# A change to a kernel

A Trainium2 kernel in Tile for eight cores. Each change is traced through the code before it is run; then its result is given, and at the end why.

## The inputs

From the reference program:

~~~python
kernel_name = 'mk_seq_preln_d1_jaxref_r8_e4fd31'
_drawn_inputs = setup_float32
def setup_float32(seed: int=0):
    np.random.seed(seed)
    _w = jnp.asarray
    def _L0_attn_setup():
        import jax, jax.numpy as jnp
        import numpy as np
        HIDDEN = 256
        NUM_HEADS = 16
        HEAD_DIM = 128
        WINDOW = 128
        ROPE_THETA = 10000.0
        B, L = (1, 512)
        def _apply_rotary(x, cos, sin):
            d2 = x.shape[-1] // 2
            x1, x2 = (x[..., :d2], x[..., d2:])
            return jnp.concatenate([x1 * cos - x2 * sin, x2 * cos + x1 * sin], axis=-1)
        key = jax.random.key(0)
        k0, k1, k2, k3, k4 = jax.random.split(key, 5)
        s = 1.0 / np.sqrt(HIDDEN)
        return {'hidden_states': jax.random.normal(k0, (B, L, HIDDEN), dtype=jnp.float32), 'wq': jax.random.normal(k1, (HIDDEN, NUM_HEADS * HEAD_DIM), dtype=jnp.float32) * s, 'wk': jax.random.normal(k2, (HIDDEN, NUM_HEADS * HEAD_DIM), dtype=jnp.float32) * s, 'wv': jax.random.normal(k3, (HIDDEN, NUM_HEADS * HEAD_DIM), dtype=jnp.float32) * s, 'wo': jax.random.normal(k4, (NUM_HEADS * HEAD_DIM, HIDDEN), dtype=jnp.float32) * s}
    _L0_attn_in = _L0_attn_setup()
    def _L0_ffn_setup():
        import jax, jax.numpy as jnp
        import numpy as np
        EPS = 1e-08
        def _bit_quant(w):
            scale = jnp.maximum(jnp.mean(jnp.abs(w)), EPS)
            w_ternary = jnp.clip(jnp.round(w / scale), -1.0, 1.0)
            return w + jax.lax.stop_gradient(w_ternary - w)
        key = jax.random.key(0)
        k = jax.random.split(key, 5)
        emb, dff = (256, 1024)
        B, S = (4, 256)
        x = jax.random.normal(k[0], (B, S, emb), dtype=jnp.float32)
        w1 = jax.random.normal(k[1], (dff, emb), dtype=jnp.float32) * 0.02
        b1 = jax.random.normal(k[2], (dff,), dtype=jnp.float32) * 0.02
        w2 = jax.random.normal(k[3], (emb, dff), dtype=jnp.float32) * 0.02
        b2 = jax.random.normal(k[4], (emb,), dtype=jnp.float32) * 0.02
        return {'x': x, 'w1': w1, 'b1': b1, 'w2': w2, 'b2': b2}
    _L0_ffn_in = _L0_ffn_setup()
    _d = {'L0_attn_hidden_states': _L0_attn_in['hidden_states'], 'L0_attn_wq': _L0_attn_in['wq'], 'L0_attn_wk': _L0_attn_in['wk'], 'L0_attn_wv': _L0_attn_in['wv'], 'L0_attn_wo': _L0_attn_in['wo'], 'L0_ffn_w1': _L0_ffn_in['w1'], 'L0_ffn_b1': _L0_ffn_in['b1'], 'L0_ffn_w2': _L0_ffn_in['w2'], 'L0_ffn_b2': _L0_ffn_in['b2']}
    _x0 = _d['L0_attn_hidden_states']
    _d['L0_attn_hidden_states'] = jax.random.normal(jax.random.fold_in(jax.random.key(0), 1), (1, 1024, 256), dtype=_x0.dtype)
    del _x0
    return _d
def setup_float32(seed=0):
    import zlib
    import numpy as np
    out = dict(_drawn_inputs(seed))
    spreads = {}
    factors = {'L0_ffn_b1': 42.62, 'L0_ffn_b2': 64.0}
    for name, (base, spread) in spreads.items():
        noise = np.random.default_rng([zlib.crc32(name.encode()), seed]).standard_normal(out[name].shape)
        drawn = base * np.exp(spread * noise) if base else spread * noise
        out[name] = jnp.asarray(drawn.astype(out[name].dtype))
    for name, factor in factors.items():
        out[name] = (out[name] * factor).astype(out[name].dtype)
    return out
def setup_inputs():
    return {k: jnp.asarray(v).astype(jnp.bfloat16) for k, v in setup_float32(0).items()}
~~~

## The kernel

This version passes the check below.

~~~python
import numpy as np
import ml_dtypes
import concourse.bass as bass
from concourse import mybir
from concourse.libnrt import (
    PhysicalAddress,
    get_dma_mask_from_physical,
    logical_to_physical_core_id,
)
BF = mybir.dt.bfloat16
F32 = mybir.dt.float32
ALU = mybir.AluOpType
ACT = mybir.ActivationFunctionType
AX = mybir.AxisListType
ET = mybir.EngineType
EPS = 1e-5
NEG = -1e30
SCALE = 128 ** -0.5
ALL = ("core_a", "core_b", "hbm")
def input_shard_spec():
    return {
        "L0_attn_wq": (None, "hbm"),
        "L0_attn_wk": (None, "hbm"),
        "L0_attn_wv": (None, "hbm"),
        "L0_attn_wo": ("hbm", None),
        "L0_ffn_w1": (ALL, None),
        "L0_ffn_w2": (None, ALL),
    }
def _tables():
    inv = 1.0 / 10000.0 ** (np.arange(0, 128, 2, dtype=np.float64) / 128)
    f = inv[:, None] * np.arange(384, dtype=np.float64)[None, :]
    t = np.stack([np.cos(f), np.sin(f)], axis=1)
    return np.concatenate([t, t], axis=0).astype(ml_dtypes.bfloat16)
def _masks():
    q = np.arange(128)[:, None]
    k = np.arange(128)[None, :]
    prev = np.where(k > q, 0.0, NEG)
    diag = np.where(k <= q, 0.0, NEG)
    return np.concatenate([prev, diag], axis=1).astype(ml_dtypes.bfloat16)
def _flags():
    f = np.zeros((8, 128, 4), np.float32)
    f[2:, :, 0] = 1.0
    f[:2, :, 1] = NEG
    f[0::2, :, 2] = 1.0
    f[1::2, :, 3] = 1.0
    return f
def _sel():
    return np.repeat(np.eye(8), 128, axis=1).astype(ml_dtypes.bfloat16)
def kernel(tc, ins, outs):
    nc = tc.nc
    x = ins["L0_attn_hidden_states"]
    wq, wk, wv, wo = (ins["L0_attn_" + n] for n in ("wq", "wk", "wv", "wo"))
    w1, b1, w2, b2 = (ins["L0_ffn_" + n] for n in ("w1", "b1", "w2", "b2"))
    out = outs[0]
    cs_d = nc.inline_tensor(_tables(), "rope_table")
    mk_d = nc.inline_tensor(_masks(), "mask_table")
    fl_d = nc.inline_tensor(_flags(), "flag_table")
    id_d = nc.inline_tensor(np.eye(128, dtype=ml_dtypes.bfloat16), "ident_table")
    se_d = nc.inline_tensor(_sel(), "sel_table")
    from contextlib import ExitStack
    with ExitStack() as es:
        cp = es.enter_context(tc.tile_pool(name="const", bufs=1))
        wp = es.enter_context(tc.tile_pool(name="work", bufs=3))
        sp = es.enter_context(tc.tile_pool(name="small", bufs=8))
        pp = es.enter_context(tc.tile_pool(name="psum", bufs=1, space=bass.MemoryType.PSUM))
        def ps_tile(name, shape=(128, 512), dt=F32, tag="mm", bufs=3):
            return pp.tile(list(shape), dt, name=name, tag=tag, bufs=bufs)
        wf_sb = cp.tile([128, 2, 256], BF, name="wf_sb")
        nc.scalar.dma_start(out=wf_sb[:, 0, :], in_=w1[:, :])
        nc.scalar.dma_start(
            out=wf_sb[:, 1, :].rearrange("p (t f) -> p t f", t=2), in_=w2.rearrange("(t p) f -> p t f", p=128)
        )
        pid = nc.sync.partition_id()
        g = pid // 2
        xt = cp.tile([128, 3, 256], BF, name="xt")
        xr = x.rearrange("b (t p) d -> p (b t) d", p=128)
        own0 = nc.sync.snap(g * 2)
        hal0 = nc.sync.snap(g * 7 // 4)
        nc.sync.dma_start(out=xt[:, 1:3, :], in_=xr[:, bass.ds(own0, 2), :])
        nc.sync.dma_start(out=xt[:, 0:1, :], in_=xr[:, bass.ds(hal0, 1), :])
        flag = cp.tile([128, 4], F32, name="flag")
        nc.sync.dma_start(out=flag[:], in_=fl_d[bass.ds(pid, 1), :, :].rearrange("a p c -> p (a c)"))
        ident = cp.tile([128, 128], BF, name="ident")
        nc.sync.dma_start(out=ident[:], in_=id_d[:])
        cs = cp.tile([128, 3, 640], BF, name="cs")
        mask1 = cp.tile([128, 256], BF, name="mask1")
        wqp = cp.tile([128, 2, 2, 2, 4, 64], BF, name="wqp")
        wkp = cp.tile([128, 2, 2, 2, 4, 64], BF, name="wkp")
        wv_sb = cp.tile([128, 2, 2, 512], BF, name="wv_sb")
        def load_perm(dst, src, n, e):
            v = src.rearrange("(k p) (n h a c) -> k n a p h c", p=128, n=2, a=2, c=64)
            for a in range(2):
                for k in range(2):
                    e.dma_start(out=dst[:, n, k, a], in_=v[k, n, a])
        def load_v(n, e):
            e.dma_start(
                out=wv_sb[:, n], in_=wv.rearrange("(k p) n -> p k n", p=128)[:, :, n * 512:(n + 1) * 512]
            )
        load_perm(wqp, wq, 0, nc.sync)
        load_perm(wkp, wk, 0, nc.sync)
        nc.sync.dma_start(out=cs[:, 0:2, 0:384], in_=cs_d[:])
        nc.sync.dma_start(out=mask1[:], in_=mk_d[:])
        load_v(0, nc.sync)
        load_perm(wqp, wq, 1, nc.sync)
        load_perm(wkp, wk, 1, nc.sync)
        load_v(1, nc.sync)
        wo_sb = cp.tile([128, 8, 256], BF, name="wo_sb")
        nc.sync.dma_start(out=wo_sb[:], in_=wo.rearrange("(h p) d -> p h d", p=128))
        xo = cp.tile([128, 256], BF, name="xo")
        nc.sync.dma_start(out=xo[:].unsqueeze(1), in_=xr[:, bass.ds(pid, 1), :])
        b1_sb = cp.tile([8, 128], BF, name="b1_sb")
        nc.sync.dma_start(out=b1_sb[:], in_=b1.rearrange("(t p) -> t p", p=128))
        b2_sb = cp.tile([1, 256], BF, name="b2_sb")
        nc.sync.dma_start(out=b2_sb[:], in_=b2.rearrange("(o d) -> o d", o=1))
        sel = cp.tile([8, 1024], BF, name="sel")
        nc.sync.dma_start(out=sel[:], in_=se_d[:])
        wsum = cp.tile([128, 2], F32, name="wsum")
        wsplit = cp.tile([128, 3, 2], BF, name="wsplit")
        wsum_r = cp.tile([128, 8, 6], BF, name="wsum_r")
        fsend = cp.tile([128, 512], BF, name="fsend")
        fT = cp.tile([128, 8, 512], BF, name="fT")
        ysend = cp.tile([128, 512], BF, name="ysend")
        yrecv = cp.tile([128, 256], BF, name="yrecv")
        zsend = cp.tile([128, 256], BF, name="zsend")
        gath = [cp.tile([128, 4, 256], BF, name="gath%d" % t) for t in range(2)]
        dum = cp.tile([128, 512], BF, name="dum")
        nc.vector.memset(dum[:], 0.0)
        nc.vector.memset(gath[0][:], 0.0)
        nc.vector.memset(gath[1][:], 0.0)
        ones = cp.tile([128, 128], BF, name="ones")
        nc.vector.memset(ones[:], 1.0)
        one1 = cp.tile([1, 128], BF, name="one1")
        nc.vector.memset(one1[:], 1.0)
        mhalf = cp.tile([128, 3], F32, name="mhalf")
        nc.vector.memset(mhalf[:], -0.5)
        epsc = cp.tile([128, 1], F32, name="epsc")
        nc.vector.memset(epsc[:], EPS)
        scr = cp.tile([128, 1], F32, name="scr")
        nc.vector.memset(scr[:], 0.0)
        cc = es.enter_context(
            tc.collective(
                replica_groups=[list(range(8))],
                shared_outs=[wsum_r[:], fT[:], yrecv[:], gath[0][:], gath[1][:]],
                sems=5,
            )
        )
        s_w, s_f, s_y, s_z0, s_z1 = cc.sems
        def route(arm, r):
            me = int(arm) % 128
            rank = arm.logical % 8
            dst = logical_to_physical_core_id(arm.logical - rank + r, arm.node_id_4)
            pa = PhysicalAddress.from_phys(dst, node_id=arm.node_id_4)
            return dict(pid=pa.pnc, routing_id=pa.rid, dma_engine_mask=get_dma_mask_from_physical(me, dst))
        es.enter_context(tc.manual_schedule(engines={ET.PE, ET.Activation, ET.DVE, ET.Pool}))
        def warm(n, src, tag):
            wps = ps_tile("wps", tag=tag, bufs=1)
            for _ in range(n):
                nc.tensor.matmul(wps[:], dum[:, 0:128], src, start=True, stop=True)
        nc.scalar.activation(out=scr[:], in_=mhalf[:, 0:1], func=ACT.Sqrt, scale=-1.0)
        warm(15, dum[:], "s0")
        junk = cp.tile([128, 256], BF, name="junk")
        for i in range(2):
            nc.scalar.activation(out=junk[:], in_=wf_sb[:, i, :], func=ACT.Abs, accum_out=wsum[:, i:i + 1])
        rest = cp.tile([128, 2], F32, name="rest")
        def send_sums():
            for t in range(3):
                cur = wsum if t == 0 else rest
                nc.gpsimd.tensor_copy(out=wsplit[:, t, :], in_=cur[:])
                if t < 2:
                    nc.gpsimd.tensor_tensor(out=rest[:], in0=cur[:], in1=wsplit[:, t, :], op=ALU.subtract)
            cc.remote_dma_broadcast_einops(
                wsum_r[:], wsplit[:].rearrange("p a b -> p (a b)"), remote_sem=s_w, repeat="R p f -> S p R f"
            )
        def layernorm(src, order, xn, use_sqrt, hook=None):
            nt = len(order)
            st = sp.tile([128, nt, 6], F32, name="bnst")
            mv = sp.tile([128, nt, 2], F32, name="bnmv")
            rs = sp.tile([128, nt], F32, name="rstd")
            for t in order:
                nc.vector.bn_stats(out=st[:, t, :], in_=src[:, t, :])
            for t in order:
                nc.vector.bn_aggr(out=mv[:, t, :], in_=st[:, t, :])
            if use_sqrt:
                sd = sp.tile([128, nt], F32, name="sd")
                nc.scalar.activation(out=sd[:], in_=mv[:, :, 1], func=ACT.Sqrt, bias=epsc[:])
                if hook is not None:
                    hook()
                nc.vector.reciprocal(out=rs[:], in_=sd[:])
                nc.scalar.activation(out=scr[:], in_=sd[:, 0:1], func=ACT.Exp, scale=0.0)
            else:
                ve = sp.tile([128, nt], F32, name="vare")
                nc.vector.tensor_scalar(out=ve[:], in0=mv[:, :, 1], scalar1=EPS, scalar2=None, op0=ALU.add)
                nc.gpsimd.tensor_tensor(out=rs[:], in0=ve[:], in1=mhalf[:, 0:nt], op=ALU.pow)
            for t in order:
                nc.vector.tensor_scalar(
                    out=xn[:, t, :], in0=src[:, t, :], scalar1=mv[:, t, 0:1], scalar2=rs[:, t:t + 1],
                    op0=ALU.subtract, op1=ALU.mult,
                )
        xn = cp.tile([128, 3, 256], BF, name="xn")
        layernorm(xt, (1, 2, 0), xn, True, send_sums)
        xnT = cp.tile([128, 2, 384], BF, name="xnT")
        for t in (1, 2, 0):
            ps = ps_tile("tp", (128, 2, 128), BF)
            for k in range(2):
                nc.tensor.transpose(ps[:, k, :], xn[:, t, k * 128:(k + 1) * 128], ident[:])
            if t == 2:
                nc.scalar.copy(out=xnT[:, :, t * 128:(t + 1) * 128], in_=ps[:])
            else:
                nc.vector.tensor_copy(out=xnT[:, :, t * 128:(t + 1) * 128], in_=ps[:])
        dsel = cp.tile([128, 2, 128], BF, name="dsel")
        mask0 = cp.tile([128, 256], BF, name="mask0")
        def tables():
            nc.gpsimd.tensor_copy(out=cs[:, 0:2, 384:640], in_=cs[:, 0:2, 128:384])
            nc.vector.tensor_scalar(out=cs[:, 2, 0:384], in0=cs[:, 1, 0:384], scalar1=-1.0, scalar2=None, op0=ALU.mult)
            nc.vector.tensor_scalar(out=cs[:, 2, 384:640], in0=cs[:, 1, 128:384], scalar1=-1.0, scalar2=None, op0=ALU.mult)
            nc.gpsimd.tensor_copy(out=mask0[:, 128:256], in_=mask1[:, 128:256])
            nc.gpsimd.tensor_scalar(
                out=mask0[:, 0:128], in0=mask1[:, 0:128], scalar1=flag[:, 1:2], scalar2=None, op0=ALU.add
            )
            for t in range(2):
                nc.gpsimd.tensor_scalar(
                    out=dsel[:, t, :], in0=ident[:], scalar1=flag[:, 2 + t:3 + t], scalar2=None, op0=ALU.mult
                )
        v_sb = cp.tile([128, 3, 1024], BF, name="v_sb")
        oT = cp.tile([128, 8, 256], BF, name="oT")
        y_ps = ps_tile("y_ps", (128, 2, 256), tag="y", bufs=1)
        V = {}
        def v_mm(n, t):
            ps = ps_tile("vps")
            V[n, t] = ps
            for k in range(2):
                nc.tensor.matmul(
                    ps[:], xnT[:, k, t * 128:(t + 1) * 128], wv_sb[:, n, k], start=(k == 0), stop=(k == 1)
                )
        def v_ev(n, t):
            nc.scalar.copy(out=v_sb[:, t, n * 512:(n + 1) * 512], in_=V[n, t][:])
        QK, PQ, PK = {}, {}, {}
        def w_of(wp_, hp, k, ab):
            return wp_[:, hp // 2, k, ab, (hp % 2) * 2:(hp % 2) * 2 + 2, :].rearrange("p h c -> p (h c)")
        def q_mm(hp):
            QK[hp] = wp.tile([128, 2, 640], BF, name="qk")
            PQ[hp] = ps_tile("psq", (128, 2, 256))
            for ab in range(2):
                for k in range(2):
                    nc.tensor.matmul(
                        PQ[hp][:, ab, :], w_of(wqp, hp, k, ab), xnT[:, k, 128:384], start=(k == 0), stop=(k == 1)
                    )
        def q_ev(hp):
            nc.scalar.copy(out=QK[hp][:, :, 384:640], in_=PQ[hp][:])
        def k_mm(hp, ab):
            PK[hp, ab] = ps_tile("psk", (128, 384))
            for k in range(2):
                nc.tensor.matmul(
                    PK[hp, ab][:], w_of(wkp, hp, k, ab), xnT[:, k, :], start=(k == 0), stop=(k == 1)
                )
        def k_ev(hp, ab, on_dve=False):
            (nc.vector.tensor_copy if on_dve else nc.scalar.copy)(out=QK[hp][:, ab, 0:384], in_=PK[hp, ab][:])
        T1, T2, QR = {}, {}, {}
        def rope_t1(hp):
            T1[hp] = wp.tile([128, 2, 640], BF, name="t1", bufs=2)
            nc.vector.tensor_tensor(
                out=T1[hp][:], in0=QK[hp][:], in1=cs[:, 0:1, :].broadcast_to([128, 2, 640]), op=ALU.mult
            )
        def rope_t2(hp, e):
            T2[hp] = wp.tile([128, 2, 640], BF, name="t2", bufs=2)
            e.tensor_tensor(out=T2[hp][:, 1, :], in0=QK[hp][:, 0, :], in1=cs[:, 1, :], op=ALU.mult)
            e.tensor_tensor(out=T2[hp][:, 0, :], in0=QK[hp][:, 1, :], in1=cs[:, 2, :], op=ALU.mult)
        def rope_add(hp):
            QR[hp] = wp.tile([128, 2, 640], BF, name="qr", bufs=2)
            nc.vector.tensor_tensor(out=QR[hp][:], in0=T1[hp][:], in1=T2[hp][:], op=ALU.add)
        S, SM, NM, P, PN = {}, {}, {}, {}, {}
        def s_mm(hp):
            qr = QR[hp]
            for hh in range(2):
                st = ps_tile("s_ps%d" % hh, (128, 2, 256), tag="s%d" % hh, bufs=1)
                for j in range(2):
                    S[2 * hp + hh, j] = st[:, j, :]
            for j in range(2):
                for ab in range(2):
                    for hh in range(2):
                        b = hh * 64
                        nc.tensor.matmul(
                            S[2 * hp + hh, j], qr[b:b + 64, ab, 384 + j * 128:512 + j * 128],
                            qr[b:b + 64, ab, j * 128:j * 128 + 256], start=(ab == 0), stop=(ab == 1),
                        )
        def row_max(h, j):
            sm = wp.tile([128, 256], F32, name="sm", bufs=6)
            nm = sp.tile([128, 1], F32, name="nm")
            nc.vector.tensor_tensor_reduce(
                out=sm[:], in0=S[h, j], in1=(mask0 if j == 0 else mask1)[:], scale=-SCALE, scalar=3e38,
                op0=ALU.add, op1=ALU.min, accum_out=nm[:],
            )
            SM[h, j], NM[h, j] = sm, nm
        def exp(h, j):
            if j == 0:
                P[h] = wp.tile([128, 2, 256], BF, name="p", bufs=4), sp.tile([128, 2], F32, name="l")
            p, l = P[h]
            nc.scalar.activation(
                out=p[:, j, :], in_=SM[h, j][:], func=ACT.Exp, bias=NM[h, j][:], scale=-1.0, accum_out=l[:, j:j + 1]
            )
        def norm(h):
            p, l = P[h]
            rl = sp.tile([128, 2], F32, name="rl")
            nc.vector.reciprocal(out=rl[:], in_=l[:])
            pn = wp.tile([128, 2, 256], BF, name="pn", bufs=4)
            for jj in range(2):
                nc.vector.tensor_scalar(
                    out=pn[:, jj, :], in0=p[:, jj, :], scalar1=rl[:, jj:jj + 1], scalar2=None, op0=ALU.mult
                )
            PN[h] = pn
        PT, HB = {}, {}
        def p_tr(h):
            HB[h] = ps_tile("hb", (128, 512), tag="h%d" % (h % 2), bufs=1)
            dst = HB[h][:, 256:512].bitcast(BF).rearrange("p (a b) -> p a b", a=4)
            for j in range(2):
                for kb in range(2):
                    nc.tensor.transpose(dst[:, 2 * j + kb, :], PN[h][:, j, kb * 128:(kb + 1) * 128], ident[:])
        def p_ev(h, on_act=False):
            pT = wp.tile([128, 4, 128], BF, name="pT")
            src = HB[h][:, 256:512].bitcast(BF).rearrange("p (a b) -> p a b", a=4)
            (nc.scalar.copy if on_act else nc.vector.tensor_copy)(out=pT[:], in_=src)
            PT[h] = pT
        def pv(h):
            pT = PT[h]
            ops = HB[h][:, 0:256]
            PT[h] = ops
            hs = slice(h * 128, (h + 1) * 128)
            nc.tensor.matmul(
                ops, v_sb[:, 1, hs], pT[:, 1:3, :].rearrange("p a b -> p (a b)"), start=True, stop=False
            )
            nc.tensor.matmul(ops[:, 0:128], v_sb[:, 0, hs], pT[:, 0, :], start=False, stop=False)
            nc.tensor.matmul(ops[:, 128:256], v_sb[:, 2, hs], pT[:, 3, :], start=False, stop=True)
        def o_ev(h):
            nc.scalar.copy(out=oT[:, h, :], in_=PT[h])
        def wo_mm(h):
            for j in range(2):
                nc.tensor.matmul(
                    y_ps[:, j, :], oT[:, h, j * 128:(j + 1) * 128], wo_sb[:, h, :],
                    start=(h == 0 and j == 0), stop=(h == 7 and j == 1),
                )
        thr = cp.tile([128, 2], F32, name="thr")
        nthr = cp.tile([128, 2], F32, name="nthr")
        gt = cp.tile([128, 2, 256], BF, name="gt")
        lt = cp.tile([128, 2, 256], BF, name="lt")
        tern = cp.tile([128, 2, 256], BF, name="tern")
        wtot = cp.tile([128, 2], F32, name="wtot")
        TPS = {}
        def ffn_tot():
            cc.wait_inc(s_w, 16, acquire=[wsum_r[:]])
            TPS[0] = ps_tile("tps", (128, 48), tag="h0", bufs=1)
            nc.tensor.matmul(TPS[0][:], ones[:], wsum_r[:].rearrange("p r c -> p (r c)"), start=True, stop=True)
        def ffn_thr():
            tps = TPS[0]
            nc.vector.tensor_reduce(
                out=wtot[:], in_=tps[:].rearrange("p (r c) -> p c r", c=2), op=ALU.add, axis=AX.X
            )
            nc.vector.tensor_scalar(out=thr[:], in0=wtot[:], scalar1=0.5 / 262144, scalar2=0.5e-8, op0=ALU.mult, op1=ALU.max)
            nc.vector.tensor_scalar(out=nthr[:], in0=wtot[:], scalar1=-0.5 / 262144, scalar2=-0.5e-8, op0=ALU.mult, op1=ALU.min)
        def ffn_cmp(i):
                nc.vector.tensor_scalar(out=gt[:, i], in0=wf_sb[:, i], scalar1=thr[:, i:i + 1], scalar2=None, op0=ALU.is_gt)
                nc.vector.tensor_scalar(out=lt[:, i], in0=wf_sb[:, i], scalar1=nthr[:, i:i + 1], scalar2=None, op0=ALU.is_lt)
        def ffn_sub():
            nc.vector.tensor_tensor(out=tern[:], in0=gt[:], in1=lt[:], op=ALU.subtract)
        FT = {}
        def ffn_tr():
            FT[0] = ps_tile("ftp", (128, 2, 2, 128), BF, tag="h1", bufs=1)
            for i in range(2):
                for t in range(2):
                    nc.tensor.transpose(FT[0][:, i, t, :], tern[:, i, t * 128:(t + 1) * 128], ident[:])
        def ffn_send():
            nc.scalar.copy(out=fsend[:], in_=FT[0][:].rearrange("p a b c -> p (a b c)"))
            cc.remote_dma_broadcast_einops(fT[:], fsend[:], remote_sem=s_f, repeat="R p f -> S p R f")
        def proj(hp):
            proj_q(hp)
            proj_k(hp, 0)
            proj_k(hp, 1)
        def filler(n):
            wps = ps_tile("wps")
            for _ in range(n):
                nc.tensor.matmul(wps[:], dum[:, 0:128], dum[:], start=True, stop=True)
        ffn_tot()
        q_mm(0)
        k_mm(0, 0)
        k_mm(0, 1)
        q_ev(0)
        ffn_thr()
        ffn_cmp(0)
        k_ev(0, 0, on_dve=True)
        k_ev(0, 1)
        tables()
        rope_t2(0, nc.vector)
        rope_t1(0)
        q_mm(1)
        q_ev(1)
        k_mm(1, 0)
        k_ev(1, 0)
        k_mm(1, 1)
        k_ev(1, 1)
        rope_t2(1, nc.gpsimd)
        rope_add(0)
        ffn_cmp(1)
        ffn_sub()
        for t in range(3):
            v_mm(0, t)
            v_ev(0, t)
        s_mm(0)
        for i in range(4):
            a, b = 2 * i, 2 * i + 1
            for h in (a, b):
                for j in range(2):
                    row_max(h, j)
                    exp(h, j)
            if i > 0:
                o_ev(a - 2)
            if i == 0:
                ffn_tr()
                ffn_send()
            if i < 2:
                q_mm(i + 2)
                k_mm(i + 2, 0)
                k_mm(i + 2, 1)
                q_ev(i + 2)
            if i == 0:
                filler(4)
            if i == 2:
                v_mm(1, 2)
                v_ev(1, 2)
            if i > 0:
                p_ev(b - 2)
                pv(b - 2)
            if i < 3:
                rope_t1(i + 1)
            if i > 0:
                o_ev(b - 2)
            if i < 2:
                k_ev(i + 2, 0)
                k_ev(i + 2, 1)
                rope_t2(i + 2, nc.gpsimd)
            norm(a)
            if i >= 2:
                filler(2)
            p_tr(a)
            if i < 3:
                rope_add(i + 1)
                s_mm(i + 1)
                norm(b)
                p_tr(b)
                p_ev(a)
                pv(a)
                if i > 0:
                    wo_mm(a - 2)
                    wo_mm(b - 2)
                if i == 1:
                    for t in range(2):
                        v_mm(1, t)
                        v_ev(1, t)
                if i == 2:
                    filler(2)
            else:
                wo_mm(a - 2)
                wo_mm(b - 2)
                p_ev(a, on_act=True)
                pv(a)
                o_ev(a)
                norm(b)
                p_tr(b)
                p_ev(b)
                wo_mm(a)
                pv(b)
                o_ev(b)
                wo_mm(b)
        nc.scalar.copy(out=ysend[:], in_=y_ps[:].rearrange("p a b -> p (a b)"))
        nc.scalar.activation(out=scr[:], in_=ysend[:, 0:1], func=ACT.Gelu)
        for arm in tc.SwitchCoreId([ET.Pool], n=512):
            r = arm.logical % 8
            cc.remote_dma(yrecv[:], ysend[:, (1 - r % 2) * 256:(2 - r % 2) * 256], remote_sem=s_y, **route(arm, r ^ 1))
        yz = [ps_tile("yz", (128, 256), tag=t, bufs=1) for t in ("s1", "h1")]
        for p in yz:
            nc.tensor.matmul(p[:], ident[:], xo[:], start=True, stop=False)
            nc.tensor.matmul(p[:], dsel[:, 0, :], ysend[:, 0:256], start=False, stop=False)
            nc.tensor.matmul(p[:], dsel[:, 1, :], ysend[:, 256:512], start=False, stop=False)
        nc.tensor.matmul(yz[1][:], one1[:], b2_sb[:], start=False, stop=False)
        h_ps = [ps_tile("h_ps", (128, 4, 128)) for _ in range(2)]
        for i in range(2):
            nc.tensor.matmul(
                h_ps[i][:].rearrange("p a b -> p (a b)"), b1_sb[:], sel[:, i * 512:(i + 1) * 512], start=True, stop=False
            )
        cc.wait_inc(s_f, 16, acquire=[fT[:]])
        cc.wait_inc(s_y, 16, acquire=[yrecv[:]])
        warm(4, ysend[:], "s0")
        nc.tensor.matmul(yz[0][:], ident[:], yrecv[:], start=False, stop=True)
        nc.tensor.matmul(yz[1][:], ident[:], yrecv[:], start=False, stop=False)
        warm(6, ysend[:], "s0")
        x2 = cp.tile([128, 1, 256], BF, name="x2")
        layernorm(yz[0][:].unsqueeze(1), (0,), x2, False)
        x2T = cp.tile([128, 2, 128], BF, name="x2T")
        ps = ps_tile("tp", (128, 2, 128), BF, tag="h0", bufs=1)
        for k in range(2):
            nc.tensor.transpose(ps[:, k, :], x2[:, 0, k * 128:(k + 1) * 128], ident[:])
        nc.vector.tensor_copy(out=x2T[:], in_=ps[:])
        hT = cp.tile([128, 8, 128], BF, name="hT")
        for i in range(2):
            for f in range(4):
                for k in range(2):
                    nc.tensor.matmul(
                        h_ps[i][:, f, :], fT[:, i * 4 + f, k * 128:(k + 1) * 128], x2T[:, k, :],
                        start=False, stop=(f == 3 and k == 1),
                    )
            nc.scalar.activation(out=hT[:, i * 4:i * 4 + 4, :], in_=h_ps[i][:], func=ACT.Gelu)
        for f in range(8):
            nc.tensor.matmul(yz[1][:], hT[:, f, :], fT[:, f, 256:512], start=False, stop=(f == 7))
        nc.scalar.copy(out=zsend[:], in_=yz[1][:])
        for arm in tc.SwitchCoreId([ET.Pool], n=512):
            rank = arm.logical % 8
            half = rank // 4
            sem = (s_z0, s_z1)[half]
            cc.remote_dma(gath[half][:, rank % 4, :], zsend[:], remote_sem=sem, **route(arm, 0))
            if rank == 0:
                for half, sem in ((0, s_z0), (1, s_z1)):
                    total = 0
                    for r in range(4 * half, 4 * half + 4):
                        src = logical_to_physical_core_id(arm.logical + r, arm.node_id_4)
                        total += get_dma_mask_from_physical(src, int(arm) % 128).bit_count()
                    cc.wait_inc(sem, total, acquire=[gath[half][:]])
        orr = out.rearrange("b (r p) d -> p (b r) d", p=128)
        for i in range(2):
            e = nc.sync if i == 0 else nc.scalar
            e.dma_start(out=orr[:, 4 * i:4 * i + 4], in_=gath[i][:])
~~~

## The check

Each version is built for the chip and then run in the instruction-level simulator with its race detector on. The run must end, and the outputs must be finite and agree with the reference within bounds. A version can fail by a data race, a semaphore race, a deadlock, NaN or inf, wrong values, a read of memory that it has not written, or a refusal by the build. The simulator fills memory that was never written with NaN and refuses most reads of bytes that still belong to an earlier tile. Tile gives a tile its slot at its first write; tiles of one tag take their slots in the order in which the code first writes them, while other ready work may be reordered; a deadlock over slots is found when the kernel is built.

## Change 1, to the kernel above

~~~diff
--- before.py
+++ after.py
@@ -19,6 +19,7 @@
 ALL = ("core_a", "core_b", "hbm")
 def input_shard_spec():
     return {
+        "L0_attn_hidden_states": (None, ("core_a", "core_b"), None),
         "L0_attn_wq": (None, "hbm"),
         "L0_attn_wk": (None, "hbm"),
         "L0_attn_wv": (None, "hbm"),
@@ -65,21 +66,17 @@
         pp = es.enter_context(tc.tile_pool(name="psum", bufs=1, space=bass.MemoryType.PSUM))
         def ps_tile(name, shape=(128, 512), dt=F32, tag="mm", bufs=3):
             return pp.tile(list(shape), dt, name=name, tag=tag, bufs=bufs)
+        xt = cp.tile([128, 3, 256], BF, name="xt")
+        xh = cp.tile([128, 256], BF, name="xh")
+        nc.sync.dma_start(out=xt[:, 1:3, :], in_=x.rearrange("b (t p) d -> p (b t) d", p=128))
         wf_sb = cp.tile([128, 2, 256], BF, name="wf_sb")
         nc.scalar.dma_start(out=wf_sb[:, 0, :], in_=w1[:, :])
         nc.scalar.dma_start(
             out=wf_sb[:, 1, :].rearrange("p (t f) -> p t f", t=2), in_=w2.rearrange("(t p) f -> p t f", p=128)
         )
-        pid = nc.sync.partition_id()
-        g = pid // 2
-        xt = cp.tile([128, 3, 256], BF, name="xt")
-        xr = x.rearrange("b (t p) d -> p (b t) d", p=128)
-        own0 = nc.sync.snap(g * 2)
-        hal0 = nc.sync.snap(g * 7 // 4)
-        nc.sync.dma_start(out=xt[:, 1:3, :], in_=xr[:, bass.ds(own0, 2), :])
-        nc.sync.dma_start(out=xt[:, 0:1, :], in_=xr[:, bass.ds(hal0, 1), :])
+        pid = nc.gpsimd.partition_id()
         flag = cp.tile([128, 4], F32, name="flag")
-        nc.sync.dma_start(out=flag[:], in_=fl_d[bass.ds(pid, 1), :, :].rearrange("a p c -> p (a c)"))
+        nc.gpsimd.dma_start(out=flag[:], in_=fl_d[bass.ds(pid, 1), :, :].rearrange("a p c -> p (a c)"))
         ident = cp.tile([128, 128], BF, name="ident")
         nc.sync.dma_start(out=ident[:], in_=id_d[:])
         cs = cp.tile([128, 3, 640], BF, name="cs")
@@ -106,8 +103,6 @@
         load_v(1, nc.sync)
         wo_sb = cp.tile([128, 8, 256], BF, name="wo_sb")
         nc.sync.dma_start(out=wo_sb[:], in_=wo.rearrange("(h p) d -> p h d", p=128))
-        xo = cp.tile([128, 256], BF, name="xo")
-        nc.sync.dma_start(out=xo[:].unsqueeze(1), in_=xr[:, bass.ds(pid, 1), :])
         b1_sb = cp.tile([8, 128], BF, name="b1_sb")
         nc.sync.dma_start(out=b1_sb[:], in_=b1.rearrange("(t p) -> t p", p=128))
         b2_sb = cp.tile([1, 256], BF, name="b2_sb")
@@ -123,10 +118,10 @@
         yrecv = cp.tile([128, 256], BF, name="yrecv")
         zsend = cp.tile([128, 256], BF, name="zsend")
         gath = [cp.tile([128, 4, 256], BF, name="gath%d" % t) for t in range(2)]
+        nc.vector.memset(gath[0][:], 0.0)
+        nc.vector.memset(gath[1][:], 0.0)
         dum = cp.tile([128, 512], BF, name="dum")
         nc.vector.memset(dum[:], 0.0)
-        nc.vector.memset(gath[0][:], 0.0)
-        nc.vector.memset(gath[1][:], 0.0)
         ones = cp.tile([128, 128], BF, name="ones")
         nc.vector.memset(ones[:], 1.0)
         one1 = cp.tile([1, 128], BF, name="one1")
@@ -140,11 +135,11 @@
         cc = es.enter_context(
             tc.collective(
                 replica_groups=[list(range(8))],
-                shared_outs=[wsum_r[:], fT[:], yrecv[:], gath[0][:], gath[1][:]],
-                sems=5,
+                shared_outs=[xh[:], wsum_r[:], fT[:], yrecv[:], gath[0][:], gath[1][:]],
+                sems=6,
             )
         )
-        s_w, s_f, s_y, s_z0, s_z1 = cc.sems
+        s_x, s_w, s_f, s_y, s_z0, s_z1 = cc.sems
         def route(arm, r):
             me = int(arm) % 128
             rank = arm.logical % 8
@@ -171,42 +166,48 @@
             cc.remote_dma_broadcast_einops(
                 wsum_r[:], wsplit[:].rearrange("p a b -> p (a b)"), remote_sem=s_w, repeat="R p f -> S p R f"
             )
-        def layernorm(src, order, xn, use_sqrt, hook=None):
-            nt = len(order)
-            st = sp.tile([128, nt, 6], F32, name="bnst")
-            mv = sp.tile([128, nt, 2], F32, name="bnmv")
-            rs = sp.tile([128, nt], F32, name="rstd")
-            for t in order:
+        def stats(src, n):
+            st = sp.tile([128, n, 6], F32, name="bnst")
+            mv = sp.tile([128, n, 2], F32, name="bnmv")
+            for t in range(n):
                 nc.vector.bn_stats(out=st[:, t, :], in_=src[:, t, :])
-            for t in order:
+            for t in range(n):
                 nc.vector.bn_aggr(out=mv[:, t, :], in_=st[:, t, :])
-            if use_sqrt:
-                sd = sp.tile([128, nt], F32, name="sd")
-                nc.scalar.activation(out=sd[:], in_=mv[:, :, 1], func=ACT.Sqrt, bias=epsc[:])
-                if hook is not None:
-                    hook()
-                nc.vector.reciprocal(out=rs[:], in_=sd[:])
-                nc.scalar.activation(out=scr[:], in_=sd[:, 0:1], func=ACT.Exp, scale=0.0)
-            else:
-                ve = sp.tile([128, nt], F32, name="vare")
-                nc.vector.tensor_scalar(out=ve[:], in0=mv[:, :, 1], scalar1=EPS, scalar2=None, op0=ALU.add)
-                nc.gpsimd.tensor_tensor(out=rs[:], in0=ve[:], in1=mhalf[:, 0:nt], op=ALU.pow)
-            for t in order:
-                nc.vector.tensor_scalar(
-                    out=xn[:, t, :], in0=src[:, t, :], scalar1=mv[:, t, 0:1], scalar2=rs[:, t:t + 1],
-                    op0=ALU.subtract, op1=ALU.mult,
-                )
+            return mv
+        def rstd_sqrt(mv, n):
+            sd = sp.tile([128, n], F32, name="sd")
+            nc.scalar.activation(out=sd[:], in_=mv[:, :, 1], func=ACT.Sqrt, bias=epsc[:])
+            rs = sp.tile([128, n], F32, name="rstd")
+            nc.vector.reciprocal(out=rs[:], in_=sd[:])
+            return rs
+        def normalize(dst, src, mv, rs, t):
+            nc.vector.tensor_scalar(
+                out=dst, in0=src, scalar1=mv[:, t, 0:1], scalar2=rs[:, t:t + 1], op0=ALU.subtract, op1=ALU.mult
+            )
+        for arm in tc.SwitchCoreId([ET.Pool], n=512):
+            cc.remote_dma(xh[:], xt[:, 2, :], remote_sem=s_x, **route(arm, (arm.logical % 8 + 2) % 8))
         xn = cp.tile([128, 3, 256], BF, name="xn")
-        layernorm(xt, (1, 2, 0), xn, True, send_sums)
         xnT = cp.tile([128, 2, 384], BF, name="xnT")
-        for t in (1, 2, 0):
+        def x_tr(t):
             ps = ps_tile("tp", (128, 2, 128), BF)
             for k in range(2):
                 nc.tensor.transpose(ps[:, k, :], xn[:, t, k * 128:(k + 1) * 128], ident[:])
-            if t == 2:
-                nc.scalar.copy(out=xnT[:, :, t * 128:(t + 1) * 128], in_=ps[:])
-            else:
-                nc.vector.tensor_copy(out=xnT[:, :, t * 128:(t + 1) * 128], in_=ps[:])
+            return ps
+        def x_ev(t, ps, on_act=False):
+            (nc.scalar.copy if on_act else nc.vector.tensor_copy)(out=xnT[:, :, t * 128:(t + 1) * 128], in_=ps[:])
+        mv = stats(xt[:, 1:3, :], 2)
+        rs = rstd_sqrt(mv, 2)
+        for t in range(2):
+            normalize(xn[:, 1 + t, :], xt[:, 1 + t, :], mv, rs, t)
+        tp1 = x_tr(1)
+        tp2 = x_tr(2)
+        x_ev(2, tp2, on_act=True)
+        cc.wait_inc(s_x, 16, acquire=[xh[:]])
+        mv = stats(xh[:].unsqueeze(1), 1)
+        x_ev(1, tp1)
+        rs = rstd_sqrt(mv, 1)
+        normalize(xn[:, 0, :], xh[:], mv, rs, 0)
+        send_sums()
         dsel = cp.tile([128, 2, 128], BF, name="dsel")
         mask0 = cp.tile([128, 256], BF, name="mask0")
         def tables():
@@ -244,6 +245,13 @@
                 for k in range(2):
                     nc.tensor.matmul(
                         PQ[hp][:, ab, :], w_of(wqp, hp, k, ab), xnT[:, k, 128:384], start=(k == 0), stop=(k == 1)
+                    )
+        def k_mm_split(hp, ab):
+            PK[hp, ab] = ps_tile("psk", (128, 384))
+            for lo, hi in ((128, 384), (0, 128)):
+                for k in range(2):
+                    nc.tensor.matmul(
+                        PK[hp, ab][:, lo:hi], w_of(wkp, hp, k, ab), xnT[:, k, lo:hi], start=(k == 0), stop=(k == 1)
                     )
         def q_ev(hp):
             nc.scalar.copy(out=QK[hp][:, :, 384:640], in_=PQ[hp][:])
@@ -374,20 +382,21 @@
             proj_q(hp)
             proj_k(hp, 0)
             proj_k(hp, 1)
-        def filler(n):
-            wps = ps_tile("wps")
+        def filler(n, dst=None):
+            dst = ps_tile("wps") if dst is None else dst
             for _ in range(n):
-                nc.tensor.matmul(wps[:], dum[:, 0:128], dum[:], start=True, stop=True)
-        ffn_tot()
+                nc.tensor.matmul(dst, dum[:, 0:128], dum[:], start=True, stop=True)
         q_mm(0)
+        q_ev(0)
+        tp0 = x_tr(0)
+        x_ev(0, tp0)
         k_mm(0, 0)
         k_mm(0, 1)
-        q_ev(0)
-        ffn_thr()
-        ffn_cmp(0)
+        ffn_tot()
         k_ev(0, 0, on_dve=True)
         k_ev(0, 1)
         tables()
+        ffn_thr()
         rope_t2(0, nc.vector)
         rope_t1(0)
         q_mm(1)
@@ -398,12 +407,15 @@
         k_ev(1, 1)
         rope_t2(1, nc.gpsimd)
         rope_add(0)
+        ffn_cmp(0)
         ffn_cmp(1)
         ffn_sub()
         for t in range(3):
             v_mm(0, t)
             v_ev(0, t)
+        nc.scalar.activation(out=scr[:], in_=epsc[:], func=ACT.Exp)
         s_mm(0)
+        yflat = y_ps[:].rearrange("p a b -> p (a b)")
         for i in range(4):
             a, b = 2 * i, 2 * i + 1
             for h in (a, b):
@@ -421,13 +433,14 @@
                 k_mm(i + 2, 1)
                 q_ev(i + 2)
             if i == 0:
-                filler(4)
-            if i == 2:
-                v_mm(1, 2)
-                v_ev(1, 2)
+                filler(4, yflat)
             if i > 0:
                 p_ev(b - 2)
                 pv(b - 2)
+            if i == 2:
+                for t in range(3):
+                    v_mm(1, t)
+                    v_ev(1, t)
             if i < 3:
                 rope_t1(i + 1)
             if i > 0:
@@ -437,8 +450,6 @@
                 k_ev(i + 2, 1)
                 rope_t2(i + 2, nc.gpsimd)
             norm(a)
-            if i >= 2:
-                filler(2)
             p_tr(a)
             if i < 3:
                 rope_add(i + 1)
@@ -450,23 +461,19 @@
                 if i > 0:
                     wo_mm(a - 2)
                     wo_mm(b - 2)
-                if i == 1:
-                    for t in range(2):
-                        v_mm(1, t)
-                        v_ev(1, t)
                 if i == 2:
-                    filler(2)
+                    filler(1)
             else:
                 wo_mm(a - 2)
                 wo_mm(b - 2)
                 p_ev(a, on_act=True)
+                norm(b)
+                p_tr(b)
                 pv(a)
                 o_ev(a)
-                norm(b)
-                p_tr(b)
                 p_ev(b)
+                pv(b)
                 wo_mm(a)
-                pv(b)
                 o_ev(b)
                 wo_mm(b)
         nc.scalar.copy(out=ysend[:], in_=y_ps[:].rearrange("p a b -> p (a b)"))
@@ -475,24 +482,32 @@
             r = arm.logical % 8
             cc.remote_dma(yrecv[:], ysend[:, (1 - r % 2) * 256:(2 - r % 2) * 256], remote_sem=s_y, **route(arm, r ^ 1))
         yz = [ps_tile("yz", (128, 256), tag=t, bufs=1) for t in ("s1", "h1")]
-        for p in yz:
-            nc.tensor.matmul(p[:], ident[:], xo[:], start=True, stop=False)
-            nc.tensor.matmul(p[:], dsel[:, 0, :], ysend[:, 0:256], start=False, stop=False)
-            nc.tensor.matmul(p[:], dsel[:, 1, :], ysend[:, 256:512], start=False, stop=False)
+        def base(p):
+            for t in range(2):
+                nc.tensor.matmul(p[:], dsel[:, t, :], xt[:, 1 + t, :], start=(t == 0), stop=False)
+            for t in range(2):
+                nc.tensor.matmul(p[:], dsel[:, t, :], ysend[:, t * 256:(t + 1) * 256], start=False, stop=False)
+        base(yz[0])
+        cc.wait_inc(s_f, 16, acquire=[fT[:]])
+        cc.wait_inc(s_y, 16, acquire=[yrecv[:]])
+        warm(2, ysend[:], "s0")
+        nc.tensor.matmul(yz[0][:], ident[:], yrecv[:], start=False, stop=True)
+        base(yz[1])
         nc.tensor.matmul(yz[1][:], one1[:], b2_sb[:], start=False, stop=False)
+        nc.tensor.matmul(yz[1][:], ident[:], yrecv[:], start=False, stop=False)
         h_ps = [ps_tile("h_ps", (128, 4, 128)) for _ in range(2)]
         for i in range(2):
             nc.tensor.matmul(
                 h_ps[i][:].rearrange("p a b -> p (a b)"), b1_sb[:], sel[:, i * 512:(i + 1) * 512], start=True, stop=False
             )
-        cc.wait_inc(s_f, 16, acquire=[fT[:]])
-        cc.wait_inc(s_y, 16, acquire=[yrecv[:]])
         warm(4, ysend[:], "s0")
-        nc.tensor.matmul(yz[0][:], ident[:], yrecv[:], start=False, stop=True)
-        nc.tensor.matmul(yz[1][:], ident[:], yrecv[:], start=False, stop=False)
-        warm(6, ysend[:], "s0")
         x2 = cp.tile([128, 1, 256], BF, name="x2")
-        layernorm(yz[0][:].unsqueeze(1), (0,), x2, False)
+        mv = stats(yz[0][:].unsqueeze(1), 1)
+        ve = sp.tile([128, 1], F32, name="vare")
+        nc.vector.tensor_scalar(out=ve[:], in0=mv[:, :, 1], scalar1=EPS, scalar2=None, op0=ALU.add)
+        rs = sp.tile([128, 1], F32, name="rstd2")
+        nc.gpsimd.tensor_tensor(out=rs[:], in0=ve[:], in1=mhalf[:, 0:1], op=ALU.pow)
+        normalize(x2[:, 0, :], yz[0][:], mv, rs, 0)
         x2T = cp.tile([128, 2, 128], BF, name="x2T")
         ps = ps_tile("tp", (128, 2, 128), BF, tag="h0", bufs=1)
         for k in range(2):
~~~

### Trace

1. The hunks, in order.
- Shard spec: `x` becomes (1, 256, 256) per core pair.
- `xt[:, 1:3, :]` gets a static load; new tile `xh`; the dynamic loads go; `pid` and the `flag` DMA move to GpSimd.
- `xo` is removed; the `gath` memsets move ahead of `dum`.
- The collective gains `xh` and `s_x`, with `sems=6`.
- `layernorm` splits into `stats`, `rstd_sqrt`, `normalize`; a remote DMA sends `xt[:, 2, :]` to rank+2; `x_tr` and `x_ev` use tag "mm"; `send_sums()` moves later.
- `k_mm_split` is defined and never called.
- `filler` takes `dst`; the prologue is reordered; `filler(4, yflat)` writes bank "y".
- `v_mm(1, t)` moves to i == 2; `filler(1)` is new; the i == 3 tail is reordered.
- `base` takes the residual from `xt` through `dsel`; `yz` and `h_ps` are reordered; the second layernorm is inlined.

2. Halo values. The old `hal0 = g * 7 // 4` gives 0, 1, 3, 5 for g = 0 to 3, which is tile 2g−1 for g ≥ 1. The pair index is `pid // 2`, and "hbm" is the low bit, matching `r ^ 1` in the `yrecv` exchange. Now rank r sends its tile 2g+1 to rank (r+2) % 8: rank 0 sends tile 1 to rank 2, rank 4 sends tile 5 to rank 6, and rank 6 sends tile 7 to rank 0. The receiver of group g gets tile 2g−1 as before. Ranks 0 and 1 get finite data that `f[:2, :, 1] = NEG` masks through `mask0`. `xt[:, 0, :]` is never written; its old readers now read `xh`, and `base` reads only `xt[:, 1 + t, :]`.

3. Does `cc.wait_inc(s_x, 16, acquire=[xh[:]])` match what arrives? Each core has exactly one sender on `s_x`. For `s_z0` and `s_z1` the kernel does not use a constant: it adds `get_dma_mask_from_physical(src, ...).bit_count()` per sender, so a point-to-point `remote_dma` raises the semaphore by the bit count of its route's mask. The constant 16 on `s_y` is for the HBM-pair neighbour `r ^ 1`. The new routes are 0→2, 2→4, 4→6, 6→0 and the odd equivalents. The Trainium skill, "Trainium Architecture — The Big Picture", states that a chip has two dies of two core pairs each, so a ring over four pairs crosses the die boundary at least twice. If any such route has fewer than 16 mask bits, `s_x` stops below 16 and that core waits for ever. The body of `get_dma_mask_from_physical` is left out, so the count cannot be settled here; the question stays open.

4. Tag "mm", `bufs=3`, in the prologue. Allocation order: tp1, tp2, psq0, tp0, psk00, psk01, psq1, psk10, psk11, three vps.
- tp0 (fourth) needs a free slot; tp1 is released by `x_ev(1, tp1)`, written earlier on DVE after the `s_x` wait and `stats`.
- psk00 needs a free slot; tp2 is released by `x_ev(2, tp2, on_act=True)`.
- psk01 needs a free slot; psq0 is released by `q_ev(0)`, which now precedes it.
- psq1 needs a free slot; tp0 is freed by `x_ev(0, tp0)`; psk10 and psk11 follow `k_ev(0, 0)` and `k_ev(0, 1)`.
Every release precedes its reuse in program order, so no slot cycle forms.

5. Reads of `xnT`. `q_mm(0)` reads columns 128:384, written by `x_ev(1)` and `x_ev(2)`. `k_mm(0, ab)` reads 0:384 after `x_ev(0, tp0)`, whose transposes read `xn[:, 0, :]` from `normalize(xn[:, 0, :], xh[:], ...)`. Pool "small" has `bufs=8`, with three `stats` calls. All bytes have writers.

6. The weight sums. `send_sums()` runs on GpSimd after the `xh` send and `wait_inc(s_x)`, and before `ffn_tot()` waits on `s_w`. Each core sends `xh` before it waits on `s_x`, and that send does not depend on `s_x`, so there is no cross-core cycle. `ffn_thr` reads `TPS[0]` (tag "h0") before `p_tr(0)` reuses the tag, and `ffn_cmp(0)` and `ffn_cmp(1)` follow `ffn_thr`.

7. `filler(4, yflat)` at i = 0 writes zeros with `start=True` over the 512 columns of `y_ps`. The first `wo_mm(0)` comes at i = 1 with `start=(h == 0 and j == 0)`. The Trainium skill, "PSUM — Partial Sum Buffer", states that such a matmul clears the written bits of the whole bank, and that matmuls complete in program order. So j = 1 finds clear bits and overwrites. No later filler targets bank "y".

8. `filler(1)` at i = 2. With `dst=None` the new line is `dst = ps_tile("wps")`, followed by `nc.tensor.matmul(dst, dum[:, 0:128], dum[:], ...)`. The old line passed `wps[:]`; the new one passes the tile object unsliced. Other calls pass access patterns: `ops` is `HB[h][:, 0:256]`, `S[...]` is `st[:, j, :]`, `yflat` is a rearranged slice. Whether the builder accepts a bare tile as output is decided in code that is left out. The shape (128, 512) fp32 fits one bank. Its slot is that of vps(1, 0), released by `v_ev(1, 0)`.

9. `v_sb` half 1. Heads 4 to 7 read columns 512:1024. At i = 2, `pv(3)` reads half 0; then `v_mm(1, t)` and `v_ev(1, t)` run for t = 0, 1, 2; `pv(4)` comes later in the same trip. The vps slots were last held by psq3, psk30, psk31, evacuated at i = 1. Writes come before reads.

10. Tail at i = 3: `o_ev(4)`, `pv(5)`, `o_ev(5)`, `p_tr(6)` in "h0", `wo_mm(4)`, `wo_mm(5)`, `p_ev(6)`, `norm(7)`, `p_tr(7)` in "h1" (free after `o_ev(5)`), `pv(6)`, `o_ev(6)`, `p_ev(7)`, `pv(7)`, `wo_mm(6)`, `o_ev(7)`, `wo_mm(7)` with the stop flag last. Each consumer follows its producer, and "pT" (3 slots) and "pn" (4 slots) suffice.

11. `base`. `dsel[:, t, :]` is identity times flag 2+t: even ranks select `xt[:, 1, :]` (tile 2g), odd ranks `xt[:, 2, :]` (tile 2g+1), which equals the old `xo` at tile `pid`. `yz[0]` in "s1" starts at t = 0 and stops at the `yrecv` matmul; `warm` writes "s0", another bank. `yz[1]` in "h1" is free after `o_ev(7)` and collects residual, `b2`, `yrecv`, then the FFN. `h_ps` takes two "mm" slots. `yrecv` and `fT` are read after their waits. The inlined `pow` on GpSimd has only SBUF operands.

12. Activation tables. The `Exp` warm-up now reads `epsc`, written by a memset. The compiler places table loads before any activation that needs one, so the moved `Sqrt` and `Exp` calls affect only time.

13. Weighing. No fault is certain from the printed lines: values, slots and PSUM groups close. Two places rest on code left out: the unsliced tile in `filler(1)`, which would be met first as a build refusal, and the constant 16 on `s_x` over routes that leave the HBM pair, which would end as a hang. The riskiest new access is the read of `xh` by `stats`, closed by `cc.wait_inc(s_x, 16, acquire=[xh[:]])` if each route has 16 mask bits. The forecast is a pass, with substantial risk from these two places.

Verdict before the run: it passes the check (chance of passing: 45 in 100).

### Result

The version deadlocked.

~~~text
concourse.bass_interp.DeadlockException: Deadlock detected!
 Core 7 deadlocked waiting for Sem105 (collective_4_88), sem=0 is_ge 64 in instruction I-9410
 Core 7 deadlocked waiting for Sem126 (PE_88), sem=200 is_ge 208 in instruction I-1741
 Core 1 dea
~~~

## Trying a fix

Step 3: likely short masks starve `s_x` on other cores. Core 7 PE=200 ends at the `x2` transposes; 208 is the first `h_ps`, so `s_f` is missing. 64 is the padded `s_z0` total. The message is cut at Core 1. Repair: count each route's bits.

~~~diff
--- before.py
+++ after.py
@@ -186,5 +186,9 @@
             )
         for arm in tc.SwitchCoreId([ET.Pool], n=512):
-            cc.remote_dma(xh[:], xt[:, 2, :], remote_sem=s_x, **route(arm, (arm.logical % 8 + 2) % 8))
+            rank = arm.logical % 8
+            cc.remote_dma(xh[:], xt[:, 2, :], remote_sem=s_x, **route(arm, (rank + 2) % 8))
+            src = logical_to_physical_core_id(arm.logical - rank + (rank + 6) % 8, arm.node_id_4)
+            total = get_dma_mask_from_physical(src, int(arm) % 128).bit_count()
+            cc.wait_inc(s_x, total, acquire=[xh[:]])
         xn = cp.tile([128, 3, 256], BF, name="xn")
         xnT = cp.tile([128, 2, 384], BF, name="xnT")
@@ -203,5 +207,4 @@
         tp2 = x_tr(2)
         x_ev(2, tp2, on_act=True)
-        cc.wait_inc(s_x, 16, acquire=[xh[:]])
         mv = stats(xh[:].unsqueeze(1), 1)
         x_ev(1, tp1)
~~~

Each arm announces the bit count of the mask its sender uses, and the join pads smaller totals, so `stats` on `xh` can start on every core. The same pattern already serves `s_z0` and `s_z1`. `s_y` keeps 16, since core 7 passed its matmul on `yrecv`. No tile or slot is added. The remaining risks are that the short count is only inferred, and that the stalled cores hid a race or wrong values. Chance of passing: 84 in 100.

The patched version passed the check.

The pass confirms that announcing each route's mask bits lets `xh` be read on every core. It also shows that on at least one core fewer than 16 increments arrive on `s_x`: only the count and the place of the `wait_inc` call differ, and the call merely declares the count. It does not show which routes are short, because the body of `get_dma_mask_from_physical` is left out. The patch cures the fault and keeps the ring exchange, giving up no part of the change. The try's evidence for leaving `s_y` at 16 covers only the route from core 6 to core 7; it is the pass that shows 16 to be enough for the other pairs in this run. That constant could be computed likewise. The patched version was not run on a chip.

## Why change 1 failed

The rule comes from the kernel's own code: a `cc.remote_dma` raises `remote_sem` by the bit count of its route's `dma_engine_mask`, which is what the `s_z0` and `s_z1` totals add up. Before the change no `cc.remote_dma` outside a pair was awaited with a constant: the gather computed its totals, and the 16 on `s_y` served only `r ^ 1`. The 16 on `s_w` and `s_f` belongs to broadcasts, in which each of the eight senders adds 2. With the same masks a chip would hang too (not run); the Trainium skill, "Debugging Trainium Hangs", names unsatisfiable semaphore waits as a cause.

The trace in hindsight. Step 3 reached the fault and left it: "the question stays open". Step 13 then leaned on "if each route has 16 mask bits" and forecast a pass, with nothing supporting that assumption. The printed code pointed the other way. The gather computes `total += get_dma_mask_from_physical(src, int(arm) % 128).bit_count()` sender by sender, which suggests that counts can differ by route, and step 3 had already found that the new ring crosses dies. That evidence favoured a hang.

Step 6 is loose in placing `send_sums()` on GpSimd after `wait_inc(s_x)`, as if that call ran there: here `cc.wait_inc` executes nothing and holds no engine, and later accesses of `xh` wait. `send_sums()` is therefore not held by `s_x`; a stall there spreads through VectorE to `ffn_send()` and so to `fT` on every core.

Step 8's doubt about the unsliced tile in `filler(1)` was no fault. The failing version built, and the patched version leaves that line alone and passes.

To carry over. When a change adds a point-to-point `cc.remote_dma` on a new route, check the count in the receiver's `cc.wait_inc` against the bit count of that route's `dma_engine_mask` for every rank. A constant taken from the `r ^ 1` exchange need not hold on other routes.
